# A change to a kernel

A Trainium2 kernel in raw Bass. Each change is traced through the code before it is run; then its result is given, and at the end why.

## The inputs

The reference program's inputs, by name, type and shape:

~~~text
x: float32 [4, 512, 256]
ctx_1024: float32 [4, 1601, 256]
L0_xattn_gamma_media: float32 [256]
L0_xattn_beta_media: float32 [256]
L0_xattn_gamma_lat: float32 [256]
L0_xattn_beta_lat: float32 [256]
L0_xattn_Wq: float32 [256, 1024]
L0_xattn_bq: float32 [1024]
L0_xattn_Wkv: float32 [256, 2048]
L0_xattn_bkv: float32 [2048]
L0_xattn_Wo: float32 [1024, 256]
L0_xattn_bo: float32 [256]
L0_ffn_w_router: float32 [256, 8]
L0_ffn_w1: float32 [8, 256, 1024]
L0_ffn_w2: float32 [8, 1024, 256]
L0_ffn_bias: float32 [1, 1, 256]
L1_xattn_Wq: float32 [256, 256]
L1_xattn_Wk: float32 [256, 256]
L1_xattn_Wv: float32 [256, 256]
L1_ffn_W1: float32 [8, 256, 1024]
L1_ffn_b1: float32 [8, 1024]
L1_ffn_W2: float32 [8, 1024, 256]
L1_ffn_b2: float32 [8, 256]
L1_ffn_Wr: float32 [256, 8]
L1_ffn_br: float32 [8]
~~~

## The kernel

This version passes the check below. Parts that the changes do not touch are left out, as marked.

~~~python
from contextlib import ExitStack
import concourse.bass as bass
from concourse import mybir
F32 = mybir.dt.float32
F16 = mybir.dt.float16
BF16 = mybir.dt.bfloat16
ALU = mybir.AluOpType
ACT = mybir.ActivationFunctionType
AX = mybir.AxisListType
P = 128
B, S, D = 4, 512, 256
M = 1601
KC = D // P
NT = B * S // P
ST = S // P
MT = -(-M // P)
MR = M - (MT - 1) * P
WS = 16.0
# ... lines 19 to 24 left out
def done(per, n, k):
    return (n + 1) * per + k + 1
def rows(j, tiles, last):
    return last if j == tiles - 1 else P
class Chain:
    def __init__(self, eng, sem, base=0, ):
        self.eng, self.sem, self.count, self.base = eng, sem, 0, base
# ... lines 32 to 38 left out
def ring(tiles, size):
    out = [j % size for j in range(tiles)]
    if tiles % size == 1:
        out[-1] = size - 2
    return out
def before(slots, j):
    same = [q for q in range(j) if slots[q] == slots[j]]
    return (0, same[-1]) if same else (-1, max(q for q in range(len(slots)) if slots[q] == slots[j]))
def attention0(nc, X, identf, io):
    KCH = chunks(J0)
    NA = 1 + len(KCH) + ST * len(KCH)
# ... lines 50 to 52 left out
    SCALE = DH0 ** -0.5 / (WS * WS)
    LAG = 2
    PR = ring(JT0, 5)
    SR = ring(JT0, 3)
    R, NS = max(PR) + 1, max(SR) + 1
    TAIL = [LAG + 1, LAG + 2, LAG + 4]
    with ExitStack() as ctx:
        def sb(name, shape, dt):
            return ctx.enter_context(nc.sbuf_tensor("a_" + name, shape, dt))
        def pb(name, shape, dt=F32):
            return ctx.enter_context(nc.psum_tensor("a_" + name, shape, dt))
        used = []
        def sem(name):
            used.append(ctx.enter_context(nc.semaphore("a_" + name)))
            return used[-1]
# ... lines 68 to 91 left out
        mc = sb("mc", [P, 2, ST], F32)
# ... lines 93 to 96 left out
        pf = sb("pf", [P, R, S], F32)
        ph, pl = sb("ph", [P, R, S], F16), sb("pl", [P, R, S], F16)
# ... lines 99 to 103 left out
        psA = [pb(f"psA{i}", [P, 512]) for i in range(2)]
        psS = [pb(f"psS{i}", [P, 512]) for i in range(NS)]
        psO = pb("psO", [P, 512])
        psW = pb("psW", [P, 2, D])
        psM = pb("psM", [P, 512])
        ring4 = psA + psS[0:2]
# ... lines 110 to 124 left out
        s_wH = sem("wH")
        s_wt = sem("wt")
        s_wL = sem("wL")
# ... lines 128 to 130 left out
        s_mc = sem("mc")
        s_mT = sem("mT")
        s_mrow = sem("mrow")
        s_sP = sem("sP")
        s_pF = sem("pF")
        s_pH = sem("pH")
        s_pL = sem("pL")
        s_pv = sem("pv")
# ... lines 139 to 146 left out
        def clear():
            with nc.Block(no_gpsimd_drain=True) as last:
                @last.gpsimd
                def _(g):
# ... lines 151 to 155 left out
        def _(sp):
# ... lines 157 to 172 left out
        def _(g):
# ... lines 174 to 224 left out
        SLOTS = pre_slots()
        NEXT = [[] for _ in range(JT0)]
# ... lines 227 to 231 left out
        NONE = [[] for _ in range(JT0)]
        @block.scalar
        def _(act):
# ... lines 235 to 261 left out
            def pre(n, h, p, what, b=None):
                if what[0] == "T":
                    turn(b, int(what[1:]))
                if what[0] != "A":
                    return
                a = int(what[1:])
                if a > len(KCH):
                    return
                act.wait_ge(s_aP, done(NA, n, a))
                act.nop(nofuse=True)
                if a == 0:
                    act.activation(qh[:, p, :], psA[0][:, :], ACT.Identity,
                                   bias=bq[:, bass.ds(h, 1)]).then_inc(s_aH, 1)
                else:
                    c0, cn = KCH[a - 1]
                    act.activation(kh[:, p, c0:c0 + cn], psA[a % 2][:, 0:cn], ACT.Identity,
                                   bias=bkv[:, bass.ds(h, 1)]).then_inc(s_aH, 1)
            def batch(b, last):
# ... lines 280 to 285 left out
                def main(h, p, slots, with_tail):
                    n = b * H0 + h
                    for j in range(JT0):
                        r = rows(j, JT0, JR0)
                        dn, pj = before(PR, j)
# ... lines 291 to 295 left out
                        act.activation(pf[0:r, PR[j], :], psS[SR[j]][0:r, :], ACT.Exp,
                                       scale=SCALE).then_inc(s_pF, 1)
                        act.wait_ge(s_pv, done(JT0, n + dn, pj))
                        act.activation(ph[0:r, PR[j], :], psS[SR[j]][0:r, :], ACT.Exp,
                                       scale=SCALE).then_inc(s_pH, 1)
# ... lines 301 to 314 left out
        def _(pe):
# ... lines 316 to 350 left out
            def value(b, i):
# ... lines 352 to 359 left out
                for k in range(KC):
                    cs = slice(j * P, j * P + r)
# ... lines 362 to 365 left out
            def pre(n, h, p, what, b=None):
                if what[0] == "T":
                    turn(b, int(what[1:]))
                    return
                if what == "mc":
                    return
                if what == "mT":
                    pe.wait_ge(s_mc, done(1, n, 0))
                    pe.wait_ge(s_rl, done(1, n, 0) - 2)
                    for it in range(ST):
                        ins = pe.transpose(psM[0:1, it * P:(it + 1) * P], mc[:, p, it:it + 1], identf[:, :])
                    ins.then_inc(s_mT, 1)
                    return
                a = int(what[1:])
                ps = psA[a % 2]
                pe.wait_ge(s_aF, done(NA, n, a - 2))
                if a == 0:
                    if isinstance(h, int) and h == 0:
                        pe.wait_ge(s_wL, done(NW, b, NG - 1))
                        pe.wait_ge(s_wl, 3)
                    for k in range(KC):
                        ws = bass.ds(h * DH0, DH0)
                        ins = triple(ps[:, 0:S], wqh[:, k, ws], wql[:, k, ws], xth[:, k, 0:S], xtl[:, k, 0:S],
                                     k == 0, k == KC - 1)
                elif a <= len(KCH):
                    c0, cn = KCH[a - 1]
                    for k in range(KC):
                        ws = bass.ds(h * DH0, DH0)
                        ins = triple(ps[:, 0:cn], wkvh[:, k, ws], wkvl[:, k, ws], xth[:, k, c0:c0 + cn],
                                     xtl[:, k, c0:c0 + cn], k == 0, k == KC - 1)
                else:
                    it, c = divmod(a - 1 - len(KCH), len(KCH))
                    c0, cn = KCH[c]
                    ins = pe.matmul(ps[:, 0:cn], qh[:, p, it * P:(it + 1) * P], kh[:, p, c0:c0 + cn],
                                    start=True, stop=True)
                ins.then_inc(s_aP, 1)
            def batch(b, last):
# ... lines 403 to 405 left out
                def pv(n, h, p, j):
                    r = rows(j, JT0, JR0)
                    vs = bass.ds(h * DH0, DH0)
                    pe.wait_ge(s_pH, done(JT0, n, j))
                    if j == 0:
                        pe.wait_ge(s_oL, done(1, n, 0) - 1)
                    pe.matmul(psO[:, :], vh[0:r, j, vs], ph[0:r, PR[j], :], start=(j == 0), stop=False)
                    pe.matmul(psO[:, :], vl[0:r, j, vs], ph[0:r, PR[j], :], start=False, stop=False)
                    pe.wait_ge(s_pL, done(JT0, n, j))
                    pe.matmul(psO[:, :], vh[0:r, j, vs], pl[0:r, PR[j], :], start=False,
                              stop=(j == JT0 - 1)).then_inc(s_pv, 1)
                def tail(n, h, p, step):
# ... lines 418 to 427 left out
                    for u in range(2):
                        it = 2 * (step - 1) + u
                        cs = slice(it * P, (it + 1) * P)
# ... lines 431 to 433 left out
                def main(h, p, slots, with_tail):
                    n = b * H0 + h
                    for j in range(JT0):
                        r = rows(j, JT0, JR0)
                        js = slice(j * P, j * P + r)
                        dn, pj = before(SR, j)
# ... lines 440 to 468 left out
        def _(v):
# ... lines 470 to 558 left out
            def value(b, i):
# ... lines 560 to 562 left out
                cs = slice(half * 512, half * 512 + 512)
                v.tensor_tensor(vl[0:r, j, cs], ring4[i % 4][0:r, :], vh[0:r, j, cs], ALU.subtract).then_inc(s_wL, 1)
            def pre(n, h, p, what, b=None):
                if what[0] == "T":
                    turn(b, int(what[1:]))
                    return
                if what == "mc":
                    v.wait_ge(s_aF, done(NA, n, NA - 1))
                    v.tensor_reduce(mc[:, p, :], mx[:, p, :, :], AX.X, ALU.max).then_inc(s_mc, 1)
                    return
                if what == "mT":
                    v.wait_ge(s_mT, done(1, n, 0))
                    v.tensor_scalar(mrow[:, p, :], psM[0:1, :], -1.0, None, ALU.mult).then_inc(s_mrow, 1)
                    return
                a = int(what[1:])
                ps = psA[a % 2]
                if a <= len(KCH):
                    v.wait_ge(s_aH, done(1 + len(KCH), n, a))
                    if a == 0:
                        v.scalar_tensor_tensor(ql[:, p, :], ps[:, :], bq[:, bass.ds(h, 1)], qh[:, p, :],
                                               ALU.add, ALU.subtract).then_inc(s_aF, 1)
                    else:
                        c0, cn = KCH[a - 1]
                        v.scalar_tensor_tensor(kl[:, p, c0:c0 + cn], ps[:, 0:cn], bkv[:, bass.ds(h, 1)],
                                               kh[:, p, c0:c0 + cn], ALU.add, ALU.subtract).then_inc(s_aF, 1)
                else:
                    it, c = divmod(a - 1 - len(KCH), len(KCH))
                    c0, cn = KCH[c]
                    v.wait_ge(s_aP, done(NA, n, a))
                    v.tensor_reduce(mx[:, p, it, c:c + 1], ps[:, 0:cn], AX.X, ALU.max).then_inc(s_aF, 1)
            def batch(b, last):
                one, two, three, four_ = ([], [], [], []) if last else norms(b + 1, NST)
                for i in range(NG, NW):
                    value(b, i)
                    q = i - NG
                    todo = one[q:q + 1]
                    if q >= NV // 3:
                        q -= NV // 3
                        per = NV - NV // 3
                        todo = todo + two[q * len(two) // per:(q + 1) * len(two) // per]
# ... lines 603 to 623 left out
                def main(h, p, slots, with_tail):
                    n = b * H0 + h
                    def low(j):
                        r = rows(j, JT0, JR0)
                        dn, pj = before(PR, j)
                        v.wait_ge(s_pH, done(JT0, n, j))
                        v.wait_ge(s_pv, done(JT0, n + dn, pj))
                        v.tensor_tensor(pl[0:r, PR[j], :], pf[0:r, PR[j], :], ph[0:r, PR[j], :],
                                        ALU.subtract).then_inc(s_pL, 1)
# ... lines 633 to 671 left out
def experts(nc, X, identf, io, layer):
    E, F = 8, 1024
    FT = F // P
# ... lines 675 to 680 left out
    MAXC = T // CH
# ... lines 682 to 686 left out
    PR = ring(FT, 4)
    HR = ring(FT, 3)
    GR = 4
    with ExitStack() as ctx:
        tag = f"f{layer}_"
        def sb(name, shape, dt=F32):
            return ctx.enter_context(nc.sbuf_tensor(tag + name, shape, dt))
        def sem(name):
            return ctx.enter_context(nc.semaphore(tag + name))
# ... lines 696 to 737 left out
        psH = [ctx.enter_context(nc.psum_tensor(tag + f"psH{i}", [P, 512], F32)) for i in range(3)]
        psX = ctx.enter_context(nc.psum_tensor(tag + "psX", [P, 512], F32))
        psY = [ctx.enter_context(nc.psum_tensor(tag + f"psY{i}", [P, 512], F32)) for i in range(2 * IT)]
        ring4 = psH + [psX]
# ... lines 742 to 789 left out
        NCONST = 5 + 2 * E + MAXC + 5
        PIECES, EARLY = FT, 2
        PH = PIECES // 2
        PS = KC * F // PH
# ... lines 794 to 805 left out
        def pe_hidden(pe, L, n, p, e, f):
            dn, pf = before(HR, f)
# ... lines 808 to 816 left out
        def pe_output(pe, L, n, p, e, f):
            ds = slice(f * D, (f + 1) * D)
# ... lines 819 to 846 left out
        def split_high(act, e, q):
            half, cs = q // PH, slice(q % PH * PS, (q % PH + 1) * PS)
# ... lines 849 to 851 left out
            act.activation(w, stage[:, half, cs], ACT.Copy, scale=WS).then_inc(s_wh, 1)
        def split_low(v, e, q):
            half, cs = q // PH, slice(q % PH * PS, (q % PH + 1) * PS)
            v.wait_ge(s_wh, e * PIECES + q + 1)
            w = [w16[:, bass.ds(e, 1), 2 * half + part, cs].rearrange("p a f -> p (a f)") for part in (0, 1)]
            v.scalar_tensor_tensor(w[1], stage[:, half, cs], WS, w[0], ALU.mult, ALU.subtract).then_inc(s_wl, 1)
        def act_turn(act, L, m, p):
            act.wait_ge(L.xP, m * 2 + p + 3)
            act.activation(xh[:, p, :, :].rearrange("p k t -> p (k t)"), psX[:, :], ACT.Copy).then_inc(L.xH, 1)
        def act_chunk(act, L, m, p, splits):
# ... lines 862 to 865 left out
            for f in range(FT):
                dn, pf = before(PR, f)
                bs = b1e[:, p, f:f + 1] if layer else 0.0
                ps = psH[HR[f]][:, 0:CH]
                act.wait_ge(L.hP, n * FT + f + 1)
                act.wait_ge(L.hU, done(FT, n + dn, pf))
                act.activation(hh[:, PR[f], :], ps, GELU, bias=bs, scale=1.0 / WS).then_inc(L.hH, 1)
                act.wait_ge(L.hL, done(FT, n + dn, pf))
                act.activation(hf[:, PR[f], :], ps, GELU, bias=bs, scale=1.0 / WS).then_inc(L.hF, 1)
# ... lines 875 to 878 left out
        def dve_turn(v, L, m, p):
            v.wait_ge(L.xH, m * 2 + p + 1)
            v.tensor_tensor(xl[:, p, :, :].rearrange("p k t -> p (k t)"), psX[:, :],
                            xh[:, p, :, :].rearrange("p k t -> p (k t)"), ALU.subtract).then_inc(L.xL, 1)
        def dve_bias(v, L, m, p, e, wait=True):
            if wait:
                v.wait_ge(L.hF, done(FT, m * 2 + p - 1, -1))
                v.nop(nofuse=True)
            v.tensor_copy(b1e[:, p, :], b1[:, bass.ds(e, 1), :].rearrange("p a f -> p (a f)")).then_inc(L.b1, 1)
        def dve_chunk(v, L, m, p, take, splits, bias_next):
            n = m * 2 + p
            for f in range(FT):
                dn, pf = before(PR, f)
                v.wait_ge(L.hF, done(FT, n, f))
                v.wait_ge(L.hU, done(FT, n + dn, pf))
                v.tensor_tensor(hl[:, PR[f], :], hf[:, PR[f], :], hh[:, PR[f], :], ALU.subtract).then_inc(L.hL, 1)
# ... lines 895 to 900 left out
            v.wait_ge(L.hU, done(FT, n, FT - 1))
            take(n)
        @block.sync
        def _(sp):
# ... lines 905 to 912 left out
            def load_weights(e, half):
                sp.wait_ge(s_wl, (e + 1) * PIECES - PIECES + (half + 1) * PH)
                if half == 0:
                    src = io[names[1]][bass.ds(e, 1)].rearrange("a (k p) f -> p (a k) f", p=P)
                    dst = stage[:, 0, :].rearrange("p (k f) -> p k f", k=KC)
                else:
                    src = io[names[2]][bass.ds(e, 1)].rearrange("a (f p) d -> p (a f) d", p=P)
                    dst = stage[:, 1, :].rearrange("p (f d) -> p f d", f=FT)
                sp.dma_start(dst, src).then_inc(s_w[half], 16)
# ... lines 922 to 965 left out
        def _(g):
# ... lines 967 to 991 left out
            g.wait_ge(s_const, NCONST)
# ... lines 993 to 1020 left out
        def _(act):
            act.sem_inc(main.hF, FT)
            act.sem_inc(main.hH, FT)
            act.wait_ge(s_small, 16 * NSMALL)
            act.activation(wrh[:, :, :], wr[:, :, :], ACT.Copy, scale=WS).then_inc(s_wr, 1)
            for i in range(GI):
                kk, q = i % KC, i // KC
                act.wait_ge(s_tP, i + 1)
                act.activation(xth[:, kk, q * 512:q * 512 + 512], ring4[i % 4][:, :], ACT.Copy).then_inc(s_tH, 1)
            act.wait_ge(s_sh, 1)
            act.activation(ex[:, :, :], sc2[:, :, :], ACT.Exp).then_inc(s_ex, 1)
# ... lines 1032 to 1051 left out
        def _(pe):
            pe.sem_inc(main.xP, 2)
            pe.sem_inc(main.hU, FT)
            pe.wait_ge(s_const, NCONST)
# ... lines 1056 to 1065 left out
            if layer:
                pe.transpose(psY[1][:, 0:E * FT], b1r[:, :], identf[0:E * FT, 0:E * FT]).then_inc(s_b1, 1)
# ... lines 1068 to 1121 left out
        def _(v):
            v.sem_inc(s_wl, PIECES)
            v.sem_inc(main.xL, 1)
            v.sem_inc(main.hL, FT)
# ... lines 1126 to 1136 left out
            v.wait_ge(s_const, NCONST)
            v.wait_ge(s_small, 16 * NSMALL)
            v.wait_ge(s_wr, 1)
            v.scalar_tensor_tensor(wrl[:, :, :], wr[:, :, :], WS, wrh[:, :, :], ALU.mult,
                                   ALU.subtract).then_inc(s_wr, 1)
# ... lines 1142 to 1148 left out
            for i in range(GI):
                kk, q = i % KC, i // KC
                cs = slice(q * 512, q * 512 + 512)
                v.wait_ge(s_tH, i + 1)
                v.tensor_tensor(xtl[:, kk, cs], ring4[i % 4][:, :], xth[:, kk, cs], ALU.subtract).then_inc(s_tL, 1)
# ... lines 1154 to 1176 left out
            v.tensor_tensor(sc2[:, :, :], lg[:, :, :], wide(m1), ALU.subtract).then_inc(s_sh, 1)
# ... lines 1178 to 1308 left out
def attention1(nc, X, identf, io):
    H, DH = 8, 32
    G = H * DH // P
    HG = H // G
    JT, JR = MT, MR
    KCH = chunks(M)
    NCK = len(KCH)
    NQ = KC * NT // 4 + G * B
    NGC = KC * -(-JT // 4)
    NV0 = NGC + G * NCK
    NW = NV0 + JT
    NA = 1 + ST * (NCK - 1)
# ... lines 1321 to 1332 stand in the diff
        def sem(name):
            return ctx.enter_context(nc.semaphore("c_" + name))
        wf = sb("wf", [P, 3, G, D])
        wth, wtl = sb("wth", [P, 3, KC, D], F16), sb("wtl", [P, 3, KC, D], F16)
        st, mv = sb("st", [P, NT, 6]), sb("mv", [P, NT, 2])
        ve, mhalf, rstd = sb("ve", [P, NT]), sb("mhalf", [P, NT]), sb("rstd", [P, NT])
        qhs, qls = sb("qhs", [P, G, B * S], F16), sb("qls", [P, G, B * S], F16)
        qst = sb("qst", [P, H, B * S], F16)
        ltn = qst[:, 0:H // 2, :].rearrange("p h n -> p (h n)").bitcast(F32).rearrange("p (t c) -> p t c", c=D)
        lth = qst[:, H // 2:H // 2 + KC, :]
        ltl = qst[:, H // 2 + KC:H, :]
        kst = sb("kst", [P, H, M], F16)
        khs, kls = sb("khs", [P, G, M], F16), sb("kls", [P, G, M], F16)
        vst = sb("vst", [P, JT, H, VC], F16)
# ... lines 1347 to 1362 stand in the diff
        s_st = sem("st")
        s_mv = sem("mv")
        s_pool = sem("pool")
        s_rstd = sem("rstd")
# ... lines 1367 to 1372 left out
        s_wH = sem("wH")
        s_wL = sem("wL")
        s_k = [sem(f"k{g}") for g in range(G)]
        s_aP = sem("aP")
        s_aF = sem("aF")
        s_mc = sem("mc")
# ... lines 1379 to 1385 stand in the diff
        s_pv = sem("pv")
        s_oF = sem("oF")
        s_tP = sem("tP")
# ... lines 1389 to 1410 stand in the diff
                sp.dma_start(wf[:, i, :, :], io[name].rearrange("(g p) c -> p g c", p=P)).then_inc(s_w, 16)
            def load_context(b):
                src = io["ctx_1024"][bass.ds(b, 1), :, :].rearrange("a m c -> (a m) c")
                sp.dma_start(cx[:, 0:MT - 1, :],
                             src[0:(MT - 1) * P, :].rearrange("(t p) c -> p t c", p=P)).then_inc(s_cx, 16)
                sp.dma_start(cx[0:MR, MT - 1, :], src[(MT - 1) * P:M, :]).then_inc(s_cx, 16)
            load_context(0)
            sp.wait_ge(s_uL, 3 + NQ)
            for h in range(H):
                r0 = (h % HG) * DH
# ... lines 1421 to 1427 stand in the diff
                        for piece, src in enumerate((khs, kls, khs)):
                            sp.dma_start(kst[piece * DH:(piece + 1) * DH, g * HG + u, :],
                                         src[u * DH:(u + 1) * DH, g, :]).then_inc(s_k[g], 16)
            with sp.Fori(0, B - 1) as b:
# ... lines 1432 to 1436 left out
        def _(g):
            g.memset(mhalf[:, :], -0.5).then_inc(s_const, 1)
            g.wait_ge(s_const, 1)
            g.wait_ge(s_mv, 1)
            g.tensor_scalar(ve[:, :], mv[:, :, 1], EPS, None, ALU.add).then_inc(s_pool, 1)
            g.wait_ge(s_pool, 1)
# ... lines 1443 to 1448 stand in the diff
            g.affine_select(out=fold[0:2 * DH, 0:DH], in_=fold[0:2 * DH, 0:DH], compare_op=ALU.not_equal, fill=1.0,
                            base=0, pattern=[[-1, DH]], channel_multiplier=1).then_inc(s_pool, 1)
            g.wait_ge(s_pool, 2)
            g.affine_select(out=fold[0:2 * DH, 0:DH], in_=fold[0:2 * DH, 0:DH], compare_op=ALU.not_equal, fill=1.0,
                            base=-DH, pattern=[[-1, DH]], channel_multiplier=1).then_inc(s_pool, 1)
            g.wait_ge(s_pool, 3)
# ... lines 1455 to 1472 stand in the diff
                ps = ring4[i % 4]
                if i < 3:
                    act.activation(wth[:, i, :, :].rearrange("p k n -> p (k n)"), ps[:, :], ACT.Copy,
                                   scale=WS).then_inc(s_uH, 1)
                elif i < 3 + KC * NT // 4:
                    k, q = (i - 3) % KC, (i - 3) // KC
                    act.activation(lth[:, k, q * 512:q * 512 + 512], ps[:, :], ACT.Copy).then_inc(s_uH, 1)
                else:
                    u = i - 3 - KC * NT // 4
                    g, b = u % G, u // G
                    act.activation(qhs[:, g, b * S:(b + 1) * S], ps[:, :], ACT.Copy, scale=1.0 / WS).then_inc(s_uH, 1)
            def event(b, i):
                act.wait_ge(s_wP, done(NW, b, i))
                if i < NGC:
                    k, q = i % KC, i // KC
                    n = min(512, M - q * 512)
                    act.activation(cth[:, k, q * 512:q * 512 + n], psA[i % 2][:, 0:n], ACT.Copy).then_inc(s_wH, 1)
                elif i < NV0:
                    g, c = divmod(i - NGC, NCK)
                    c0, cn = KCH[c]
                    act.activation(khs[:, g, c0:c0 + cn], psA[i % 2][:, 0:cn], ACT.Copy,
                                   scale=1.0 / WS).then_inc(s_wH, 1)
# ... lines 1495 to 1522 stand in the diff
                    main(h, True)
                main(H - 1, True, NONE if last else NEXT)
                out_copy(b * H + (H - 1))
            for i in range(NV0):
                event(0, i)
            with act.Fori(0, B - 1) as b:
                batch(b, False)
            batch(B - 1, True)
        @block.tensor
        def _(pe):
# ... lines 1533 to 1540 stand in the diff
                pe.matmul(out, hi, xl_, start=False, stop=False)
                return pe.matmul(out, lo, xh_, start=False, stop=last)
            pe.wait_ge(s_w, 48)
            for i in range(3 + NQ):
                ps = ring4[i % 4]
# ... lines 1546 to 1558 left out
                else:
# ... lines 1560 to 1563 left out
                    ts = slice(b * S, (b + 1) * S)
                    for k in range(KC):
                        ws = slice(g * P, (g + 1) * P)
# ... lines 1567 to 1569 left out
            pe.wait_ge(s_uL, 3 + NQ)
            pe.wait_ge(s_const, NCONST)
            def event(b, i):
                if i == 0:
                    pe.wait_ge(s_aF, (b * H) * NA + NA)
# ... lines 1575 to 1581 stand in the diff
                    pe.wait_ge(s_wL, done(NW, b, i - 2))
                elif i >= NV0 + 4:
                    pe.wait_ge(s_wL, done(NW, b, i - 4))
                if i < NGC:
                    k, q = i % KC, i // KC
                    for u in range(4):
# ... lines 1588 to 1590 left out
                        r = rows(tl, JT, JR)
                        ins = pe.transpose(psA[i % 2][:, u * P:u * P + r], cx[0:r, tl, k * P:(k + 1) * P],
                                           identf[0:r, 0:r])
                elif i < NV0:
                    g, c = divmod(i - NGC, NCK)
                    c0, cn = KCH[c]
                    for k in range(KC):
                        ws = slice(g * P, (g + 1) * P)
                        ins = triple(psA[i % 2][:, 0:cn], wth[:, 1, k, ws], wtl[:, 1, k, ws], cth[:, k, c0:c0 + cn],
                                     ctl[:, k, c0:c0 + cn], k == 0, k == KC - 1)
                else:
                    j = i - NV0
                    r = rows(j, JT, JR)
                    js = slice(j * P, j * P + r)
                    for k in range(KC):
                        ins = triple(ring4[i % 4][0:r, 0:D], cth[:, k, js], ctl[:, k, js], wth[:, 2, k, :],
                                     wtl[:, 2, k, :], k == 0, k == KC - 1)
                ins.then_inc(s_wP, 1)
            def batch(b, last):
                for i in range(NV0, NW):
                    event(b, i)
                def head(t, h, cs, r=P):
                    return t[0:r, bass.ds(h, 1), cs].rearrange("p a n -> p (a n)")
                def pre(n, h, what, first=False):
                    if what == "mc":
                        return
                    if what == "mT":
                        pe.wait_ge(s_mc, done(1, n, 0))
                        pe.wait_ge(s_tF, done(1, n, 0) - (0 if first else 1))
                        for it in range(ST):
                            ins = pe.transpose(psM[0:1, it * P:(it + 1) * P], mc[:, it:it + 1], identf[:, :])
                        ins.then_inc(s_mT, 1)
                        return
                    a = what
                    pe.wait_ge(s_aF, done(NA, n, a - 2 if a != 0 else -1))
                    if a == 0:
                        for it in range(ST):
                            c0, cn = KCH[-1]
                            ins = pe.matmul(psA[0][:, it * cn:(it + 1) * cn],
                                            head(qst, h, bass.ds(b * S + it * P, P), KR - 1),
                                            head(kst, h, slice(c0, c0 + cn), KR - 1), start=True, stop=True)
                        ins.then_inc(s_aP, 1)
                        return
                    it, c = divmod(a - 1, NCK - 1)
# ... lines 1635 to 1649 stand in the diff
                        pe.wait_ge(s_tF, done(1, n, 0))
                    else:
                        pe.wait_ge(s_mr, done(1, n, 0) + 1)
                    for it in range(ST):
                        ins = pe.matmul(psM[:, it * (DH + 1):(it + 1) * (DH + 1)], of[:, it * P:(it + 1) * P],
                                        fold[:, :], start=True, stop=True)
# ... lines 1656 to 1679 stand in the diff
                pe.wait_ge(s_q, 3 * H * 16)
                for what in sum(SLOTS, []):
                    pre(b * H, 0, what, True)
                pe.wait_ge(s_k[1], (b + 1) * (3 * HG * 16))
                main(0, SLOTS, False)
# ... lines 1685 to 1692 stand in the diff
            with pe.Fori(0, B - 1) as b:
                batch(b, False)
            batch(B - 1, True)
        @block.vector
        def _(v):
            v.sem_inc(s_wL, NW)
            v.sem_inc(s_aF, NA)
            v.sem_inc(s_mc, 1)
            v.sem_inc(s_mr, 1)
            v.sem_inc(s_pL, len(VT))
# ... lines 1703 to 1716 left out
            for i in range(3 + NQ):
                ps = ring4[i % 4]
                v.wait_ge(s_uH, i + 1)
                if i < 3:
                    v.scalar_tensor_tensor(wtl[:, i, :, :].rearrange("p k n -> p (k n)"), ps[:, :], WS,
                                           wth[:, i, :, :].rearrange("p k n -> p (k n)"), ALU.mult,
                                           ALU.subtract).then_inc(s_uL, 1)
                elif i < 3 + KC * NT // 4:
                    k, q = (i - 3) % KC, (i - 3) // KC
                    cs = slice(q * 512, q * 512 + 512)
                    v.tensor_tensor(ltl[:, k, cs], ps[:, :], lth[:, k, cs], ALU.subtract).then_inc(s_uL, 1)
                else:
                    u = i - 3 - KC * NT // 4
                    g, b = u % G, u // G
                    cs = slice(b * S, (b + 1) * S)
                    v.scalar_tensor_tensor(qls[:, g, cs], ps[:, :], 1.0 / WS, qhs[:, g, cs], ALU.mult,
                                           ALU.subtract).then_inc(s_uL, 1)
            def event(b, i):
                v.wait_ge(s_wH, done(NW, b, i))
                if i < NGC:
                    k, q = i % KC, i // KC
                    n = min(512, M - q * 512)
                    cs = slice(q * 512, q * 512 + n)
                    v.tensor_tensor(ctl[:, k, cs], psA[i % 2][:, 0:n], cth[:, k, cs], ALU.subtract).then_inc(s_wL, 1)
                elif i < NV0:
                    g, c = divmod(i - NGC, NCK)
                    c0, cn = KCH[c]
                    v.scalar_tensor_tensor(kls[:, g, c0:c0 + cn], psA[i % 2][:, 0:cn], 1.0 / WS,
                                           khs[:, g, c0:c0 + cn], ALU.mult, ALU.subtract).then_inc(s_wL, 1)
# ... lines 1746 to 1751 stand in the diff
            def batch(b, last):
                for i in range(NV0, NW):
                    event(b, i)
                def pre(n, h, what):
                    if what == "mc":
                        v.wait_ge(s_aF, done(NA, n, NA - 1))
                        v.tensor_reduce(mc[:, :], mx[:, :, :], AX.X, ALU.max).then_inc(s_mc, 1)
                        return
                    if what == "mT":
                        v.wait_ge(s_mT, done(1, n, 0))
                        v.tensor_scalar(qst[KR - 1:KR, bass.ds(h, 1), bass.ds(b * S, S)].rearrange("p a n -> p (a n)"),
                                        psM[0:1, :], -1.0, None, ALU.mult).then_inc(s_mr, 1)
                        return
                    v.wait_ge(s_aP, done(NA, n, what))
                    if what == 0:
                        cn = KCH[-1][1]
                        v.tensor_reduce(mx[:, :, NCK - 1], psA[0][:, 0:ST * cn].rearrange("p (t n) -> p t n", n=cn), AX.X,
                                        ALU.max).then_inc(s_aF, 1)
                        return
                    it, c = divmod(what - 1, NCK - 1)
                    c0, cn = KCH[c]
                    v.tensor_reduce(mx[:, it, c:c + 1], psA[what % 2][:, 0:cn], AX.X, ALU.max).then_inc(s_aF, 1)
                def tail(n, h):
                    v.wait_ge(s_tP, done(1, n, 0))
                    pt = psM[:, 0:ST * (DH + 1)].rearrange("p (t n) -> p t n", n=DH + 1)
                    v.reciprocal(rl[:, :], pt[:, :, DH]).then_inc(s_rl, 1)
                    v.wait_ge(s_rl, done(1, n, 0))
                    for it in range(ST):
# ... lines 1780 to 1802 stand in the diff
                main(0, SLOTS, False)
# ... lines 1804 to 1809 stand in the diff
            with v.Fori(0, B - 1) as b:
                batch(b, False)
            batch(B - 1, True)
            v.wait_ge(s_tF, B * H + 2)
def build(nc, io, out, phases):
    with ExitStack() as ctx:
        X = ctx.enter_context(nc.sbuf_tensor("X", [P, NT, D], F32))
        identf = ctx.enter_context(nc.sbuf_tensor("identf", [P, P], F32))
        s_id = ctx.enter_context(nc.semaphore("s_id"))
        s_out = ctx.enter_context(nc.semaphore("s_out"))
        s_x = ctx.enter_context(nc.semaphore("s_x"))
        with nc.Block(no_gpsimd_drain=True) as block:
            @block.sync
            def _(sp):
# ... lines 1824 to 1826 left out
            def _(g):
# ... lines 1828 to 1840 left out
        with nc.Block(no_gpsimd_drain=True) as block:
            @block.sync
            def _(sp):
# ... lines 1844 to 1864 left out
~~~

## The check

Each version is built for the chip and then run in the instruction-level simulator with its race detector on. The run must end, and the outputs must be finite and agree with the reference within bounds. A version can fail by a data race, a semaphore race, a deadlock, NaN or inf, wrong values, a read of memory that it has not written, or a refusal by the build. The simulator fills memory that was never written with NaN and refuses most reads of bytes that still belong to an earlier tile.

## Change 1, to the kernel above

~~~diff
--- before.py
+++ after.py
@@ -1321,12 +1321,17 @@
     SCALE = DH ** -0.5
     KR = 3 * DH + 1
     VC = 2 * DH + 1
-    LAG = 5
-    PR = ring(JT, 7)
-    SR = ring(JT, 4)
-    R, NS = max(PR) + 1, max(SR) + 1
-    VT = [2, 6, 10]
-    GT = [j for j in range(JT) if j not in VT]
+    UT = [[2 * u, 2 * u + 1] for u in range(JT // 2)] + [[JT - 1]]
+    U = len(UT)
+    LAG = 3
+    PR = ring(U, 4)
+    SR = ring(U, 2)
+    R = max(PR) + 1
+    FU = [3]
+    FT = [j for u in FU for j in UT[u]]
+    VT = [U - 1]
+    GT = [u for u in range(U) if u not in VT + FU]
+    EX = [u for u in range(U) if u not in FU]
     with ExitStack() as ctx:
         def sb(name, shape, dt=F32):
             return ctx.enter_context(nc.sbuf_tensor("c_" + name, shape, dt))
@@ -1347,16 +1352,17 @@
         cx = sb("cx", [P, JT, D])
         cth, ctl = sb("cth", [P, KC, M], F16), sb("ctl", [P, KC, M], F16)
         mx, mc = sb("mx", [P, ST, NCK]), sb("mc", [P, ST])
-        pf = sb("pf", [P, R, S])
-        ph, pl = sb("ph", [P, R, S], F16), sb("pl", [P, R, S], F16)
+        pf = sb("pf", [P, R, 2, S])
+        ph, pl = sb("ph", [P, R, 2, S], F16), sb("pl", [P, R, 2, S], F16)
+        vf = sb("vf", [P, len(FT), H, VC])
         of = sb("of", [VC, S])
         fold = sb("fold", [VC, DH + 1])
         rl = sb("rl", [P, ST])
         psA = [ctx.enter_context(nc.psum_tensor(f"c_psA{i}", [P, 512], F32)) for i in range(2)]
-        psS = [ctx.enter_context(nc.psum_tensor(f"c_psS{i}", [P, 512], F32)) for i in range(NS)]
+        psS = [ctx.enter_context(nc.psum_tensor(f"c_psS{i}", [P, 2, 512], F32)) for i in range(2)]
         psO = ctx.enter_context(nc.psum_tensor("c_psO", [P, 512], F32))
         psM = ctx.enter_context(nc.psum_tensor("c_psM", [P, 512], F32))
-        ring4 = psA + psS[0:2]
+        ring4 = psA + [psS[0][:, 0, :], psS[0][:, 1, :]]
         s_const = sem("const")
         s_w = sem("w")
         s_cx = sem("cx")
@@ -1379,7 +1385,6 @@
         s_mT = sem("mT")
         s_mr = sem("mr")
         s_sP = sem("sP")
-        s_pF = sem("pF")
         s_pH = sem("pH")
         s_pL = sem("pL")
         s_pG = sem("pG")
@@ -1389,22 +1394,26 @@
         s_rl = sem("rl")
         s_tF = sem("tF")
         block = ctx.enter_context(nc.Block(no_gpsimd_drain=True))
-        NCONST = 6
+        NCONST = 8
         names = ("L1_xattn_Wq", "L1_xattn_Wk", "L1_xattn_Wv")
-        def wait_low(eng, n, j):
-            if j in VT:
-                eng.wait_ge(s_pL, done(len(VT), n, VT.index(j)))
-            else:
-                eng.wait_ge(s_pG, done(len(GT), n, GT.index(j)))
-        SLOTS = [[] for _ in range(JT)]
+        def wait_low(eng, n, u):
+            if u in VT:
+                eng.wait_ge(s_pL, done(len(VT), n, VT.index(u)))
+            elif u in GT:
+                eng.wait_ge(s_pG, done(len(GT), n, GT.index(u)))
+        def part(t, u):
+            if len(UT[u]) == 2:
+                return t[:, :, :]
+            return t[0:JR, 0, :]
+        SLOTS = [[] for _ in range(U)]
         for a in range(NA):
-            SLOTS[a * 10 // NA].append(a)
-        SLOTS[10].append("mc")
-        SLOTS[11].append("mT")
-        NEXT = [[] for _ in range(JT)]
+            SLOTS[min(a // 3, 3) if a < 11 else 4].append(a)
+        SLOTS[5].append("mc")
+        SLOTS[6].append("mT")
+        NEXT = [[] for _ in range(U)]
         for i in range(NV0):
-            NEXT[i * JT // NV0].append(f"W{i}")
-        NONE = [[] for _ in range(JT)]
+            NEXT[i * U // NV0].append(f"W{i}")
+        NONE = [[] for _ in range(U)]
         @block.sync
         def _(sp):
             for i, name in enumerate(names):
@@ -1421,7 +1430,7 @@
                 for piece, src in enumerate((qhs, qhs, qls)):
                     sp.dma_start(qst[piece * DH:(piece + 1) * DH, h, :], src[r0:r0 + DH, h // HG, :]).then_inc(s_q, 16)
             def stack_keys(b):
-                sp.wait_ge(s_sP, (b * H) * JT + JT)
+                sp.wait_ge(s_sP, (b * H) * U + U)
                 for g in range(G):
                     sp.wait_ge(s_wL, done(NW, b, NGC + (g + 1) * NCK - 1))
                     for u in range(HG):
@@ -1443,6 +1452,7 @@
             g.tensor_tensor(rstd[:, :], ve[:, :], mhalf[:, :], ALU.pow).then_inc(s_rstd, 1)
             g.wait_ge(s_rstd, 1)
             for i, (t, val) in enumerate(((kst[3 * DH:KR, :, :], 1.0), (vst[:, :, :, 2 * DH:VC], WS),
+                                          (vf[:, :, :, DH:2 * DH], 0.0), (vf[:, :, :, 2 * DH:VC], WS),
                                           (fold[:, :], 0.0), (fold[2 * DH:VC, DH:DH + 1], 1.0))):
                 g.memset(t, val).then_inc(s_const, 1)
                 g.wait_ge(s_const, i + 2)
@@ -1455,18 +1465,16 @@
             g.sem_inc(s_const, 1)
             g.sem_inc(s_pG, len(GT))
             with g.Fori(0, B * H) as n:
-                for j in GT:
-                    r = rows(j, JT, JR)
-                    dn, pj = before(PR, j)
-                    g.wait_ge(s_pH, done(JT, n, j))
-                    g.wait_ge(s_pv, done(JT, n + dn, pj))
-                    g.tensor_tensor(pl[0:r, PR[j], :], pf[0:r, PR[j], :], ph[0:r, PR[j], :],
+                for u in GT:
+                    dn, pu = before(PR, u)
+                    g.wait_ge(s_pH, done(U, n, u))
+                    g.wait_ge(s_pv, done(U, n + dn, pu))
+                    g.tensor_tensor(part(pl[:, PR[u]], u), part(pf[:, PR[u]], u), part(ph[:, PR[u]], u),
                                     ALU.subtract).then_inc(s_pG, 1)
         @block.scalar
         def _(act):
             act.sem_inc(s_wH, NW)
-            act.sem_inc(s_pF, JT)
-            act.sem_inc(s_pH, JT)
+            act.sem_inc(s_pH, U)
             act.sem_inc(s_oF, 1)
             for i in range(3 + NQ):
                 act.wait_ge(s_uP, i + 1)
@@ -1495,28 +1503,31 @@
                 else:
                     j = i - NV0
                     r = rows(j, JT, JR)
-                    act.activation(vst[0:r, j, :, 0:DH], ring4[i % 4][0:r, 0:D].rearrange("p (h d) -> p h d", d=DH),
+                    dst = vf[0:r, FT.index(j), :, 0:DH] if j in FT else vst[0:r, j, :, 0:DH]
+                    act.activation(dst, ring4[i % 4][0:r, 0:D].rearrange("p (h d) -> p h d", d=DH),
                                    ACT.Copy).then_inc(s_wH, 1)
             def batch(b, last):
                 for i in range(NV0, NW):
                     event(b, i)
                 def out_copy(n):
-                    act.wait_ge(s_pv, done(JT, n, JT - 1))
+                    act.wait_ge(s_pv, done(U, n, U - 1))
                     act.wait_ge(s_tP, done(1, n, 0) - 1)
                     act.activation(of[:, :], psO[0:VC, :], ACT.Copy).then_inc(s_oF, 1)
                 def main(h, with_tail, slots=NONE):
                     n = b * H + h
-                    for j in range(JT):
-                        r = rows(j, JT, JR)
-                        dn, pj = before(PR, j)
-                        if with_tail and j == LAG:
+                    for u in range(U):
+                        dn, pu = before(PR, u)
+                        if with_tail and u == LAG:
                             out_copy(n - 1)
-                        act.wait_ge(s_sP, done(JT, n, j))
-                        wait_low(act, n + dn, pj)
-                        act.activation(pf[0:r, PR[j], :], psS[SR[j]][0:r, :], ACT.Exp, scale=SCALE).then_inc(s_pF, 1)
-                        act.wait_ge(s_pv, done(JT, n + dn, pj))
-                        act.activation(ph[0:r, PR[j], :], psS[SR[j]][0:r, :], ACT.Exp, scale=SCALE).then_inc(s_pH, 1)
-                        for what in slots[j]:
+                        act.wait_ge(s_sP, done(U, n, u))
+                        act.wait_ge(s_pv, done(U, n + dn, pu))
+                        exp = act.activation(part(pf[:, PR[u]], u), part(psS[SR[u]], u), ACT.Exp, scale=SCALE)
+                        if u in FU:
+                            exp.then_inc(s_pH, 1)
+                        else:
+                            act.activation(part(ph[:, PR[u]], u), part(psS[SR[u]], u), ACT.Exp,
+                                           scale=SCALE).then_inc(s_pH, 1)
+                        for what in slots[u]:
                             event(b + 1, int(what[1:]))
                 main(0, False)
                 with act.Fori(1, H - 1) as h:
@@ -1533,8 +1544,8 @@
             pe.sem_inc(s_wP, NW)
             pe.sem_inc(s_aP, NA)
             pe.sem_inc(s_mT, 1)
-            pe.sem_inc(s_sP, JT)
-            pe.sem_inc(s_pv, JT)
+            pe.sem_inc(s_sP, U)
+            pe.sem_inc(s_pv, U)
             pe.sem_inc(s_tP, 1)
             def triple(out, hi, lo, xh_, xl_, first=True, last=True):
                 pe.matmul(out, hi, xh_, start=first, stop=False)
@@ -1575,7 +1586,7 @@
                     pe.wait_ge(s_cx, b * 32 + 32)
                 elif i == NV0:
                     pe.wait_ge(s_wL, done(NW, b, NV0 - 1))
-                    pe.wait_ge(s_pH, (b * H) * JT + JT)
+                    pe.wait_ge(s_pH, (b * H) * U + U)
                 elif i == NGC:
                     pe.wait_ge(s_wL, done(NW, b, NGC - 1))
                 elif i < NV0 and i >= 2:
@@ -1635,15 +1646,24 @@
                     c0, cn = KCH[c]
                     pe.matmul(psA[a % 2][:, 0:cn], head(qst, h, bass.ds(b * S + it * P, P), KR - 1),
                               head(kst, h, slice(c0, c0 + cn), KR - 1), start=True, stop=True).then_inc(s_aP, 1)
-                def pv(n, h, j):
+                def pv(n, h, u, k):
+                    j = UT[u][k]
                     r = rows(j, JT, JR)
-                    w = vst[0:r, j, bass.ds(h, 1), :].rearrange("p a n -> p (a n)")
-                    pe.wait_ge(s_pH, done(JT, n, j))
+                    if k == 0:
+                        pe.wait_ge(s_pH, done(U, n, u))
                     if j == 0:
                         pe.wait_ge(s_oF, done(1, n, 0) - 1)
-                    pe.matmul(psO[0:VC, :], w, ph[0:r, PR[j], :], start=(j == 0), stop=False)
-                    wait_low(pe, n, j)
-                    pe.matmul(psO[0:VC, :], w, pl[0:r, PR[j], :], start=False, stop=(j == JT - 1)).then_inc(s_pv, 1)
+                    if u in FU:
+                        w = vf[0:r, FT.index(j), bass.ds(h, 1), :].rearrange("p a n -> p (a n)")
+                        ins = pe.matmul(psO[0:VC, :], w, pf[0:r, PR[u], k, :], start=(j == 0), stop=(j == JT - 1))
+                    else:
+                        w = vst[0:r, j, bass.ds(h, 1), :].rearrange("p a n -> p (a n)")
+                        pe.matmul(psO[0:VC, :], w, ph[0:r, PR[u], k, :], start=(j == 0), stop=False)
+                        if k == 0:
+                            wait_low(pe, n, u)
+                        ins = pe.matmul(psO[0:VC, :], w, pl[0:r, PR[u], k, :], start=False, stop=(j == JT - 1))
+                    if j == UT[u][-1]:
+                        ins.then_inc(s_pv, 1)
                 def tail(n, last=False):
                     pe.wait_ge(s_oF, done(1, n, 0))
                     if last:
@@ -1656,24 +1676,33 @@
                     ins.then_inc(s_tP, 1)
                 def main(h, slots, with_tail):
                     n = b * H + h
-                    for j in range(JT):
-                        r = rows(j, JT, JR)
-                        dn, pj = before(SR, j)
-                        pe.wait_ge(s_pH, done(JT, n + dn, pj))
-                        if j == 0:
+                    for u in range(U):
+                        dn, pu = before(SR, u)
+                        pe.wait_ge(s_pH, done(U, n + dn, pu))
+                        if u == 0:
                             pe.wait_ge(s_mr, done(1, n, 0))
-                        pe.matmul(psS[SR[j]][0:r, :], head(kst, h, slice(j * P, j * P + r), KR),
-                                  head(qst, h, bass.ds(b * S, S), KR), start=True, stop=True).then_inc(s_sP, 1)
-                        for what in slots[j]:
-                            if slots is NEXT:
-                                event(b + 1, int(what[1:]))
-                            else:
-                                pre(n + 1, h + 1, what)
-                        if j >= LAG:
-                            pv(n, h, j - LAG)
-                        elif with_tail:
-                            pv(n - 1, h - 1, JT - LAG + j)
-                        if with_tail and j == LAG + 1:
+                        for k, j in enumerate(UT[u]):
+                            r = rows(j, JT, JR)
+                            ins = pe.matmul(psS[SR[u]][0:r, k, :], head(kst, h, slice(j * P, j * P + r), KR),
+                                            head(qst, h, bass.ds(b * S, S), KR), start=True, stop=True)
+                        ins.then_inc(s_sP, 1)
+                        todo = list(slots[u])
+                        def fill(count):
+                            for _ in range(min(count, len(todo))):
+                                what = todo.pop(0)
+                                if slots is NEXT:
+                                    event(b + 1, int(what[1:]))
+                                else:
+                                    pre(n + 1, h + 1, what)
+                        fill(2 if u == LAG else 1)
+                        if u >= LAG or with_tail:
+                            m, g, q = (n, h, u - LAG) if u >= LAG else (n - 1, h - 1, U - LAG + u)
+                            pv(m, g, q, 0)
+                            fill(1)
+                            if len(UT[q]) == 2:
+                                pv(m, g, q, 1)
+                        fill(len(todo))
+                        if with_tail and u == LAG:
                             tail(n - 1)
                 pe.wait_ge(s_wL, done(NW, b, NW - 1))
                 pe.wait_ge(s_k[0], (b + 1) * (3 * HG * 16))
@@ -1685,8 +1714,9 @@
                 with pe.Fori(1, H - 1) as h:
                     main(h, SLOTS, True)
                 main(H - 1, NONE if last else NEXT, True)
-                for j in range(JT - LAG, JT):
-                    pv(b * H + (H - 1), H - 1, j)
+                for u in range(U - LAG, U):
+                    for k in range(len(UT[u])):
+                        pv(b * H + (H - 1), H - 1, u, k)
                 tail(b * H + (H - 1), True)
             for i in range(NV0):
                 event(0, i)
@@ -1746,6 +1776,9 @@
                 else:
                     j = i - NV0
                     r = rows(j, JT, JR)
+                    if j in FT:
+                        v.sem_inc(s_wL, 1)
+                        return
                     v.tensor_tensor(vst[0:r, j, :, DH:2 * DH],
                                     ring4[i % 4][0:r, 0:D].rearrange("p (h d) -> p h d", d=DH),
                                     vst[0:r, j, :, 0:DH], ALU.subtract).then_inc(s_wL, 1)
@@ -1780,23 +1813,24 @@
                         xs = X[:, bass.ds(b * ST + it, 1), bass.ds(h * DH, DH)].rearrange("p a c -> p (a c)")
                         ins = v.scalar_tensor_tensor(xs, pt[:, it, 0:DH], rl[:, it:it + 1], xs, ALU.mult, ALU.add)
                     ins.then_inc(s_tF, 1)
+                def low(n, u):
+                    dn, pu = before(PR, u)
+                    v.wait_ge(s_pH, done(U, n, u))
+                    v.wait_ge(s_pv, done(U, n + dn, pu))
+                    v.tensor_tensor(part(pl[:, PR[u]], u), part(pf[:, PR[u]], u), part(ph[:, PR[u]], u),
+                                    ALU.subtract).then_inc(s_pL, 1)
                 def main(h, slots, with_tail):
                     n = b * H + h
-                    for slot in range(JT):
-                        j = slot - 2
-                        if j in VT:
-                            r = rows(j, JT, JR)
-                            dn, pj = before(PR, j)
-                            v.wait_ge(s_pH, done(JT, n, j))
-                            v.wait_ge(s_pv, done(JT, n + dn, pj))
-                            v.tensor_tensor(pl[0:r, PR[j], :], pf[0:r, PR[j], :], ph[0:r, PR[j], :],
-                                            ALU.subtract).then_inc(s_pL, 1)
+                    for slot in range(U):
+                        u = (slot - 1) % U
+                        if u in VT and (slot > 0 or with_tail):
+                            low(n if slot > 0 else n - 1, u)
                         for what in slots[slot]:
                             if slots is NEXT:
                                 event(b + 1, int(what[1:]))
                             else:
                                 pre(n + 1, h + 1, what)
-                        if with_tail and slot == LAG + 2:
+                        if with_tail and slot == LAG:
                             tail(n - 1, h - 1)
                 for what in sum(SLOTS, []):
                     pre(b * H, 0, what)
@@ -1804,6 +1838,7 @@
                 with v.Fori(1, H - 1) as h:
                     main(h, SLOTS, True)
                 main(H - 1, NONE if last else NEXT, True)
+                low(b * H + (H - 1), U - 1)
                 tail(b * H + (H - 1), H - 1)
             for i in range(NV0):
                 event(0, i)
~~~

### Trace

1. Hunks in order.
 - Constants: pairs `UT`, `U`, `LAG = 3`, new `PR`, `SR`, `FU`, `FT`, `VT`, `GT`.
 - SBUF: `pf`, `ph`, `pl` become pair slots; new fp32 `vf`.
 - PSUM: `psS` becomes two 2-bank tensors; `ring4` uses the halves of `psS[0]`.
 - Semaphores: `s_pF` removed; `NCONST` 8; `s_sP`, `s_pH`, `s_pv` count units.
 - Slot tables and `stack_keys` rescaled; Pool memsets `vf` and runs the low parts of `GT`.
 - ACT: one or two exps per unit; values for `FT` go to `vf`.
 - PE: `pv` by half, `fill`, tail at `u == LAG`.
 - DVE: `v.sem_inc(s_wL, 1)` for `FT`; `low` for u=6 deferred to the next head.

2. Numbers. JT=13, JR=65, U=7. `PR = [0,1,2,3,0,1,2]`. `SR`: 7 % 2 == 1, so the last is size-2 = 0, giving [0,1,0,1,0,1,0]. FU=[3], FT=[6,7], VT=[6], GT=[0,1,2,4,5]. PSUM banks: psA 2, psS 4, psO 1, psM 1, exactly 8. Each matmul writes one bank (`psS[SR[u]][0:r, k, :]`). ACT reads two banks in one instruction, which the Trainium skill's advanced-details page allows.

3. Space. Old pf/ph/pl: 7*(2048+2*1024)=28672 B; new: 4*2*4096=32768 B. `vf` adds 2*8*65*4=4160 B. Growth is 8256 B. The printed tensors with X and identf add to about 196.3 kB against about 213 kB usable, so it fits.

4. Constants. `s_const` gets 1 for mhalf, 6 for the listed memsets, 1 for the closing `g.sem_inc`: 8 = NCONST. Columns 0..31 of `vf` come from ACT, 32..63 are 0 and 64 is WS, so `fold` adds them as it adds hi and lo. fp32 by fp32 matmul is already used with `of` and `fold`. Every byte of `vf` that PE reads is written, and PE waits on `s_const` and on `s_wL` to NW-1.

5. Does ACT overwrite `pf` while Pool or DVE still reads it, now that `wait_low(act, ...)` is gone? ACT waits `s_pv, done(U, n + dn, pu)`; the PE matmul that raises it follows `wait_low(pe, n, u)`. For u=4 that is pv(n,0), after Pool's low 0. For u=3 no low exists, and the reader is PE itself. No overwrite. `ph[:, 3]` and `pl[:, 3]` are never read.

6. The score ring. u=0 shares slot 0 with u=6 of the previous head: `before(SR,0)` is (-1, 6), so PE waits for pH of (n-1, 6). ACT for that unit needs pv(n-1, 2), issued at u=5 of head n-1. No cycle. At u=2, pH(n,0) needs pv(n-1,4), issued at u=0. At u=3 PE needs pH(n,1), which needs pv(n-1,5), issued at u=1.

7. Deferred `low(n-1, 6)` on DVE at slot 0: it waits pH(n-1,6) and pv(n-1,2), both met without head n. PE needs it in pv(n-1,6) at u=2, after DVE slot 0. Head 0 skips it, and `low(b*H+(H-1), U-1)` closes each batch: H calls, matching `done(1, n, 0)`.

8. Tail. ACT `out_copy(n-1)` at u=3 waits s_pv for (n-1,6), issued at PE u=2. PE pv(n,0) waits oF(n-1); tail(n-1) ends PE u=3; DVE's tail comes after slot 3, whose PE producers precede the tail. mT at slot 6 follows. Ordered, no deadlock.

9. `NEXT`, with chunks of at most 512 columns assumed (that line is left out): NGC=8, NCK=4, NV0=16, NW=29. The tightest place is event 8 in u=3, which waits `s_wL` of event 7. Event 7 is issued just before by `fill(2)`; ACT's event 7 needs sP(n,3), already issued, and pv(n-1,3). It proceeds.

10. DVE value events. FT=[6,7] are i=22 and 23, where the code is `v.wait_ge(s_wH, done(NW, b, i))`, `v.sem_inc(s_wL, 1)`, `return`. Event 21 just before is `v.tensor_tensor(...).then_inc(s_wL, 1)`, reading `ring4[21 % 4]` = psA[1]. Does the standalone increment come after that tensor_tensor has completed? No DVE instruction is attached to it. The Trainium skill's PSUM page states that a semaphore increment on a sequencer-only instruction waits only for earlier instructions to be dispatched, not to complete.

11. Could the s_wH wait supply the order? ACT event 22 follows PE event 22, which waits `s_wL, done(NW, b, i - 4)`, event 18. ACT 21 finishing releases both DVE's tensor_tensor 21 and ACT 22; nothing makes ACT 22 wait for DVE 21. Both are copies of 256 elements and take similar time, so the order is open.

12. Consequence. PE event 25 waits `s_wL` for event 21, 22 increments past the base. These can be events 0..21, or 0..20 plus the `sem_inc` of 22. In the second case PE writes ring4[1] = psA[1] while DVE may still read it for event 21. Event 24, waiting on event 20, has the same defect through 22 and 23. So one wait can be met by different increments, and a PSUM overwrite may follow.

13. Is there precedent for this form? The printed `v.sem_inc(s_wL, NW)` is ahead of all work, and `g.sem_inc(s_const, 1)` follows waits on Pool's own memsets and on `s_pool`. The new one has no such wait on s_wL. The final wait for NW-1 needs every increment, so `vst` and `vf` are complete when scores start.

14. Weighing. Rings, slots, tail, memory and counts close. The one open fault is the unattached `sem_inc` on s_wL between completion increments of the same semaphore, met in the first batch's value events. The forecast is a semaphore race there, ahead of the psA[1] overwrite it permits. The remaining doubt is whether the simulator keeps a standalone increment behind earlier DVE work.

Verdict before the run: it fails with a semaphore race (chance of passing: 36 in 100).

### Result

The version was refused by the build.

~~~text
AssertionError: a register-held lhsT / LDWEIGHTS address is not supported with float32 operands
  line 1724, in _: batch(b, False)
  line 1715, in batch: main(h, SLOTS, True)
  line 1700, in main: pv(m, g, q, 0)
  line 1658, in pv: ins = pe.matmul(psO[0:VC, :], w, pf[0:r, PR[u], k, :], start=(j == 0), stop=(j == JT - 1))
~~~

## Trying a fix

The message says that a float32 stationary operand may not have a register-held address. In `pv`, unit 3 (`FU`) takes `w = vf[0:r, FT.index(j), bass.ds(h, 1), :]`; inside `pe.Fori(1, H - 1)`, `h` is a register, and the change made `vf` float32 where `vst` is float16. A repair must give PE a fixed float32 address holding the current head's values. ACT can copy them just before the unit 3 exp: its existing `s_pv` wait is for unit 3 of the previous head, the copy's last reader, and the exp's `s_pH` releases PE. No other printed float32 stationary operand in `attention1` is indexed by `h`. Steps 10 to 12 name a second fault, the unordered `v.sem_inc(s_wL, 1)`; a wait on the preceding event's count closes it.

~~~diff
--- before.py
+++ after.py
@@ -1356,4 +1356,5 @@
         ph, pl = sb("ph", [P, R, 2, S], F16), sb("pl", [P, R, 2, S], F16)
         vf = sb("vf", [P, len(FT), H, VC])
+        vfh = sb("vfh", [P, len(FT), VC])
         of = sb("of", [VC, S])
         fold = sb("fold", [VC, DH + 1])
@@ -1522,4 +1523,7 @@
                         act.wait_ge(s_sP, done(U, n, u))
                         act.wait_ge(s_pv, done(U, n + dn, pu))
+                        if u in FU:
+                            act.activation(vfh[:, :, :],
+                                           vf[:, :, bass.ds(h, 1), :].rearrange("p t a n -> p t (a n)"), ACT.Copy)
                         exp = act.activation(part(pf[:, PR[u]], u), part(psS[SR[u]], u), ACT.Exp, scale=SCALE)
                         if u in FU:
@@ -1655,5 +1659,5 @@
                         pe.wait_ge(s_oF, done(1, n, 0) - 1)
                     if u in FU:
-                        w = vf[0:r, FT.index(j), bass.ds(h, 1), :].rearrange("p a n -> p (a n)")
+                        w = vfh[0:r, FT.index(j), :]
                         ins = pe.matmul(psO[0:VC, :], w, pf[0:r, PR[u], k, :], start=(j == 0), stop=(j == JT - 1))
                     else:
@@ -1778,4 +1782,5 @@
                     r = rows(j, JT, JR)
                     if j in FT:
+                        v.wait_ge(s_wL, done(NW, b, i - 1))
                         v.sem_inc(s_wL, 1)
                         return
~~~

PE now reads `vfh` at a fixed address, while the register offset moves to an ACT input. The copy follows all `vf` writes through `s_const`, `s_wL` and `s_sP`, and the next copy waits for unit 3's `s_pv`. `vfh` adds 520 bytes per partition, within the room of step 3. The DVE wait counts only earlier increments, so it cannot deadlock. The risks are ACT's register-held input and a fault in the DVE code, which the build had not reached. Chance of passing: 77 in 100.

The patched version passed the check.

The run confirms that the build accepts the staged weights; the patched version was not run on a chip. It cures the fault for the check and keeps unit 3's fp32 product, at the cost of one more ACT copy per head. The try's "must" was too strong: float16 weights in two parts, as in `vst`, would also meet the rule, but they would give up unit 3's single fp32 product. The added DVE wait was not tested alone, so the run proves neither its need nor its effect.

## Why change 1 failed

The rule is the build's own: a float32 stationary operand needs an address fixed at build time, whatever engine order surrounds it. Before the change the weights indexed by the head, `vst` and `kst`/`qst`, were F16, which the rule does not touch. The printed fp32 weights of `attention1`, `of`, `mc` and `cx`, are sliced by Python integers, so their addresses were already static.

On a chip. The build refuses this version, so no program exists and nothing reaches a chip.

The trace in hindsight. Step 4 missed the fault. Its sentence "fp32 by fp32 matmul is already used with `of` and `fold`" is true, but the step took matching dtypes as proof of legality and did not compare addressing. The printed code showed the difference: `of[:, it * P:(it + 1) * P]` has a static offset, while `bass.ds(h, 1)` on `vf` sits under `pe.Fori`. That difference should have been left as an open risk about the build.

Steps 10 to 14 then rested the forecast on `v.sem_inc(s_wL, 1)`. Failure was forecast rightly, but for another reason. Step 11 also called both instructions copies: DVE's event 21 is an `ALU.subtract`, which leaves the order just as open. That increment carries no completion of the preceding `tensor_tensor`, yet no run tried it as written: the build stopped first, and the patched version puts `v.wait_ge(s_wL, done(NW, b, i - 1))` ahead of it. The wait orders the increment after the ones that PE's waits count, which makes it safe. The 8256 B of growth in step 3 holds, as do the ring slots of step 2.

To carry over. When a matmul's stationary operand is float32, check whether its slice uses a register, such as a loop's: the build refuses a register-held lhsT address with float32 operands, and a static-offset fp32 matmul elsewhere is no precedent.
